# Patch transformer block with latent attention and top-four routed head attention

A Trainium2 kernel in raw Bass, and a series of changes to it. Each change is traced through the code, then its result is given.

The kernel embeds 16 patches plus a class token for 128 images, runs a first attention on rotated queries and latent keys and values, and then a second attention in which each image uses four of sixteen heads chosen by a router. Five engine programs run side by side, and semaphores alone order them: the tensor engine multiplies into eight PSUM banks, the scalar engine and the DVE copy banks out and do the softmax, GpSimd does elementwise work and the final indirect loads, and the sync engine loads and stores. The first attention loops over `NU` units with double-buffered `kx`, `p1` and `p1T`. The second loops over `NV` rounds of `PU` pairs, gathering tokens into `xg` with one-hot matmuls, projecting them with each tile's head weights and storing `o2` rows to DRAM. The large tile `r3` is reused, so `xg`, `q2` and `k2` lie over earlier queries, keys and latents.

## The inputs

The reference program's inputs, by name, type and shape:

~~~text
x: float32 [128, 3, 64, 64]
cls_tok: float32 [1, 1, 256]
L0_tok_W: float32 [256, 768]
L0_tok_b: float32 [256]
L0_tok_pos_emb: float32 [16, 256]
L0_attn_wq: float32 [256, 256]
L0_attn_wk_a: float32 [64, 256]
L0_attn_wk_b: float32 [256, 64]
L0_attn_wv_a: float32 [64, 256]
L0_attn_wv_b: float32 [256, 64]
L0_attn_wo: float32 [256, 256]
L0_ffn_Wq: float32 [256, 1024]
L0_ffn_bq: float32 [1024]
L0_ffn_Wk: float32 [256, 1024]
L0_ffn_bk: float32 [1024]
L0_ffn_Wv: float32 [256, 1024]
L0_ffn_bv: float32 [1024]
L0_ffn_Wr: float32 [256, 16]
L0_ffn_br: float32 [16]
L0_ffn_Wo: float32 [256, 256]
L0_ffn_bo: float32 [256]
~~~

## The kernel

This version passes the check below. Parts that the changes do not touch are left out, as marked.

~~~python
from contextlib import ExitStack
import concourse.bass as bass
from concourse import mybir
ALU = mybir.AluOpType
ACT = mybir.ActivationFunctionType
AX_X = mybir.AxisListType.X
F32 = mybir.dt.float32
F16 = mybir.dt.float16
I32 = mybir.dt.int32
P = 128
B = 128
D = 256
KT = D // P
NPATCH = 16
NTOK = NPATCH + 1
PDIM = 768
PKT = PDIM // P
NH1, HD1 = 16, 16
NE, HD2 = 16, 64
NSLOT = 4
EPS = 1e-5
BANK = 512
QROW = 32
IPG = P // QROW
NGRP = B // IPG
CHUNKS = [[0]] + [[4 * c + 1 + i for i in range(4)] for c in range(NPATCH // 4)]
UG = 2
UI = UG * IPG
NU = NGRP // UG
HH = NH1 // 2
ROWH = HH * NTOK
TP = 4
TU = 16
PU = TP * TU
GU = PU // IPG
NV = -(-(B * NSLOT + NE * (TP - 1)) // TP // TU)
NTILE = NV * TU
NPAIR = NTILE * TP
XS, WS = 16.0, 64.0
CONSTS = {}
_at = 0
CST_FIRST = 0
for _name, _n in (("ident", P), ("own_head", HH), ("even", 1), ("odd", 1), ("eps", 1), ("eps_scaled", 1), ("cos", D), ("sin", D),
                  ("before", P), ("one", P), ("tri", NE * NE), ("tile_starts", B // TP), ("pair", NPAIR),
                  ("row", 2), ("slot", NSLOT * NE), ("br", NE)):
    CONSTS[_name] = (_at, _at + _n)
    _at += _n
    if _name == "sin":
        CST_FIRST = _at
NCONST = _at
def free(ap, *dims):
    return bass.AP(ap.tensor, ap.offset, [tuple(ap.ap[0])] + [tuple(d) for d in dims])
def flat(ap):
    return ap.rearrange("p a b -> p (a b)")
def build(nc, a, out, pair_rows):
    with ExitStack() as ctx:
        def sb(name, cols, dt=F32):
            return ctx.enter_context(nc.sbuf_tensor(name, [P, cols], dt))
        def sem(name):
            return ctx.enter_context(nc.semaphore(name))
# ... lines 61 to 81 left out
        oT = qr
        kr = r3[:, 4352:8704].rearrange("p (f n) -> p f n", f=2)
        lat = r3[:, 8704:8704 + B * QROW]
        p1 = lat[:, 0:2048].rearrange("p (u b q) -> p u b q", u=2, b=32)
        p1T = lat[:, 2048:4096].rearrange("p (u b q) -> p u b q", u=2, b=32)
        xg = r3[:, 0:8192].bitcast(F16).rearrange("p (u k n) -> p u k n", u=2, k=2 * KT)
        q2 = r3[0:HD2, 8192:8192 + 2 * PU * NTOK].rearrange("p (u n) -> p u n", u=2)
        k2 = r3[0:HD2, 10368:10368 + 2 * PU * NTOK].rearrange("p (u n) -> p u n", u=2)
        h = sb("h", NTOK * D)[:, :].rearrange("p (n d) -> p n d", n=NTOK)
        wh = sb("wh", KT * NE * 192, F16)[:, :].rearrange("p (k e d) -> p k e d", k=KT, e=NE)
        wl = sb("wl", KT * NE * 192, F16)[:, :].rearrange("p (k e d) -> p k e d", k=KT, e=NE)
        wb = sb("wb", NE * 192, F16)[:, :].rearrange("p (e d) -> p e d", e=NE)
        ones = sb("ones", P, F16)
        ident16 = sb("ident16", P, F16)
        pairs_of = sb("pairs_of", NPAIR, F16)
        cst = sb("cst", NCONST)
        wq = sb("wq", KT * 2 * D)[:, :].rearrange("p (k t d) -> p k t d", k=KT, t=2)
        wlat = sb("wlat", KT * P)[:, :].rearrange("p (k d) -> p k d", k=KT)
        wk = sb("wk", 2 * D)[:, :].rearrange("p (t d) -> p t d", t=2)
# ... lines 101 to 121 left out
        ps = ctx.enter_context(nc.psum_tensor("ps", [P, 8 * BANK], F32))
        def bank(i, lo=0, hi=BANK):
            return ps[:, i * BANK + lo:i * BANK + hi]
        def const(name):
            lo, hi = CONSTS[name]
            return cst[:, lo:hi]
        ident = const("ident")
        ld = {n: sem(f"ld_{n}") for n in
              ("tokw", "x0_0", "x0_1", "x0_2", "x0_3", "x1", "x2", "x3", "cst", "cst_rest", "cls", "pos0", "pos1", "tokb", "wq", "wlat", "wk", "wv",
               "wo1", "wo2", "wr", "bo", "w0", "w1", "w2", "w3", "w4", "w5")}
        ps_clear = sem("ps_clear")
        lat_clear = sem("lat_clear")
        p1_clear = sem("p1_clear")
        hb_ready = sem("hb_ready")
        embedded = sem("embedded")
        h_ready = sem("h_ready")
        st_ready = sem("st_ready")
        mv_ready = sem("mv_ready")
        sd_ready = sem("sd_ready")
# ... lines 141 to 188 left out
        head_col = sem("head_col")
        head_row = sem("head_row")
        heads_ready = sem("heads_ready")
        pairs_ready = sem("pairs_ready")
        idx_ready = sem("idx_ready")
        hbo_ready = sem("hbo_ready")
        xg_clear = sem("xg_clear")
        p2_clear = sem("p2_clear")
        fill_done = sem("fill_done")
        fill_act = sem("fill_act")
        fill_dve = sem("fill_dve")
        qk_done = sem("qk_done")
        q2_ready = sem("q2_ready")
        k2_ready = sem("k2_ready")
# ... lines 203 to 221 left out
        def turned_pairs(c):
            return sum(-(-len(x) // 2) for x in CHUNKS[:c + 1])
        NPROJ = 4 * len(CHUNKS)
        HALF_PROJ = NPROJ // 2
        NFILL = 9
        FILL_ACT = [0, 2, 4, 6, 8]
        FILL_DVE = [1, 3, 5, 7]
        QK_ROUNDS = [range(0, 6), range(6, 11), range(11, TU)]
        TCOL = TP * NTOK
        block = ctx.enter_context(nc.Block())
        @block.sync
        def _(sp):
            def load(name, dst, src):
                sp.dma_start(dst, src).then_inc(ld[name], 16)
            load("cls", h[:, 0, :], a["cls"].partition_broadcast(P))
            load("tokw", tokw, a["tokw"])
            def patches(i):
                load(f"x0_{i}", xT[:, 0, :, P * i:P * i + P], a["x"][0, :, :, P * i:P * i + P])
# ... lines 240 to 258 left out
            load("bo", bo[:, :], a["bo"].partition_broadcast(P))
            sp.wait_ge(lat_in, len(CHUNKS))
            sp.wait_ge(proj_in, NPROJ)
            for s in range(4):
                load(f"w{s}", wst[:, s, :], a["w"][s])
            for s in range(2):
                sp.wait_ge(w_low, s + 1)
                load(f"w{4 + s}", wst[:, s, :], a["w"][4 + s])
            for v in range(NV):
                sp.wait_ge(o2_ready, v + 1)
                rows = pair_rows[v * PU:(v + 1) * PU, :].rearrange("(g j) (q d) -> j q g d", j=IPG, q=NTOK)
                for j in range(IPG):
                    sp.dma_start(rows[j, 0:16], o2[QROW * j:QROW * j + 16, v % 2]).then_inc(o2_stored[v % 2], 16)
                for j in range(IPG):
                    sp.dma_start(rows[j, 16:17], o2[QROW * j + 16:QROW * j + 17, v % 2])\
                        .then_inc(o2_stored[v % 2], 16)
            for c in CHUNKS:
                sp.wait_ge(y_ready, c[-1] + 1)
                sp.dma_start(out[:, c[0]:c[-1] + 1, :], h[:, c[0]:c[-1] + 1, :]).then_inc(stored, 16)
            sp.wait_ge(stored, 16 * len(CHUNKS))
        @block.gpsimd
        def _(pool):
# ... lines 281 to 283 left out
            def bias(n):
                pool.tensor_tensor(h[:, n, :], h[:, n, :], tokb[:, :], ALU.add).then_inc(hb_ready, 1)
            def rotate(w, i):
                pool.tensor_tensor(w[:, 0, :], w[:, 0, :], const("cos"), ALU.mult).then_inc(turning, 1)
                pool.tensor_tensor(w[:, 1, :], w[:, 1, :], const("sin"), ALU.mult).then_inc(turning, 1)
                pool.wait_ge(turning, 2 * i + 2)
                pool.tensor_tensor(w[:, 0, :], w[:, 0, :], w[:, 1, :], ALU.add).then_inc(rotated, 1)
            for n in CHUNKS[1]:
                bias(n)
# ... lines 293 to 302 left out
            def expand(u):
                if u >= 2:
                    pool.wait_ge(s_done, u - 1)
                pool.tensor_tensor(
                    free(kx[:, u % 2, 0, :], (ROWH, UI), (NTOK, HH), (1, NTOK)),
                    free(kr[:, 0, UI * NTOK * u:], (NTOK, UI), (0, HH), (1, NTOK)),
                    free(const("own_head"), (0, UI), (1, HH), (0, NTOK)), ALU.mult).then_inc(kx0_ready, 1)
            def normalise(u):
                pool.wait_ge(rinv_ready, u + 1)
                pool.tensor_tensor(p1[:, u % 2, :, 0:NTOK], p1[:, u % 2, :, 0:NTOK],
                                   free(rinv[:, u % 2, :], (1, 32), (0, NTOK)), ALU.mult).then_inc(norm_done, 1)
            pool.wait_ge(proj_act, HALF_PROJ)
            pool.wait_ge(proj_dve, HALF_PROJ)
            pool.wait_ge(embedded, NPATCH)
            expand(0)
            expand(1)
            pool.wait_ge(v_in, NGRP // 4)
            pool.memset(p1, 0.0).then_inc(p1_clear, 1)
            for u in range(NU):
                if u + 2 < NU:
                    expand(u + 2)
                normalise(u)
            pool.wait_ge(wo1_done, NTOK)
            pool.memset(xg, 0.0).then_inc(xg_clear, 1)
            pool.memset(p2, 0.0).then_inc(p2_clear, 1)
            pool.wait_ge(ld["bo"], 16)
            pool.wait_ge(xs_ready, NTOK)
            for n in range(NTOK):
                pool.tensor_tensor(h[:, n, :], h[:, n, :], bo[:, :], ALU.add).then_inc(hbo_ready, 1)
            for i in range(2):
                pool.wait_ge(o2_stored[i], len(range(i, NV, 2)) * 8 * 16)
            pool.wait_ge(idx_ready, 1)
            for s in range(NSLOT):
                pool.indirect_dma_start(og[:, s, :], None, pair_rows,
                                        bass.IndirectOffsetOnAxis(ap=idx[:, s:s + 1], axis=0))\
                    .then_inc(og_ready[s], 16)
        @block.scalar
        def _(act):
            def turned(c, k):
                i = (turned_pairs(c - 1) if c else 0) + k
                act.wait_ge(xn_turned, i + 1)
                if c >= 2:
                    act.wait_ge(proj_in, 4 * (c - 2) + 2)
                    act.wait_ge(lat_in, c - 1)
                n = min(2, len(CHUNKS[c]) - 2 * k) * P
                nc.scalar.activation(free(xnT[:, c % 2, 0, 2 * P * k:], (512, KT), (1, n)),
                                     free(bank(2 + k), (256, KT), (1, n)), ACT.Copy).then_inc(xnT_ready, 1)
            def project_out(r):
                act.wait_ge(proj_in, r + 1)
                chunk = CHUNKS[r // 4]
                nc.scalar.activation(free((qr if r % 4 < 2 else kr)[:, r % 2, chunk[0]:], (1, len(chunk)), (NTOK, B)),
                                     free(bank(4 + r % 4), (P, len(chunk)), (1, P)), ACT.Copy).then_inc(proj_act, 1)
            act.wait_ge(ld["cst"], 16)
            act.wait_ge(lat_clear, 1)
            def deviation(n):
                act.wait_ge(mv_ready, n + 1)
                nc.scalar.activation(sd[:, n:n + 1], mv[:, n, 1:2], ACT.Sqrt, bias=const("eps")).then_inc(sd_ready, 1)
            def latents_out(c):
                chunk = CHUNKS[c]
                act.wait_ge(lat_in, c + 1)
                for g in range(UG):
                    nc.scalar.activation(
                        free(lat[:, chunk[0] + P * g:], (1, len(chunk)), (QROW * UI, NU), (QROW, IPG)),
                        free(bank(2, g), (P, len(chunk)), (UI, NU), (UG, IPG)), ACT.Copy).then_inc(lat_ready, 1)
            deviation(0)
            for c in range(1, len(CHUNKS) + 1):
# ... lines 369 to 382 left out
            def v1_out(r):
                act.wait_ge(v_in, r + 1)
                nc.scalar.activation(free(v1[:, 2 * r, :], (1, BANK)), bank(4 + r % 4), ACT.Copy).then_inc(v_act, 1)
            def expand(u):
                if u >= 2:
                    act.wait_ge(s_done, u - 1)
                for e in range(HH):
                    lo = CONSTS["own_head"][0] + e
                    nc.scalar.activation(free(kx[:, u % 2, 1, e * NTOK:], (ROWH, UI), (1, NTOK)),
                                         free(kr[:, 1, UI * NTOK * u:], (NTOK, UI), (1, NTOK)), ACT.Copy,
                                         scale=cst[:, lo:lo + 1]).then_inc(kx1_ready, 1)
# ... lines 394 to 403 left out
            def odd_heads(u):
                act.wait_ge(pv_done, IPG * (u + 1))
                if u >= 1:
                    act.wait_ge(oT_ready, 2 * u)
                nc.scalar.activation(free(odd_part[:, 0, :], (136, 2), (NTOK, UI), (1, NTOK)),
                                     free(bank(4 + 2 * (u % 2), NTOK), (2 * NTOK, 2), (P, UI), (1, NTOK)),
                                     ACT.Copy, scale=const("odd")).then_inc(odd_ready, 1)
            def split_high(s):
                act.wait_ge(ld[f"w{s}"], 16)
                dst = free(wh[:, s // 2, NE // 2 * (s % 2), :] if s < 4 else wb[:, NE // 2 * (s - 4), :], (1, 1536))
                nc.scalar.activation(dst, wst[:, s % 4, :], ACT.Copy, scale=WS).then_inc(w_high, 1)
            for i in range(NU + 3):
# ... lines 416 to 426 left out
                if i % 2 == 0 and 2 <= i < 14:
                    split_high(i // 2 - 1)
            nc.scalar.activation(ident16[:, :], ident, ACT.Copy).then_inc(small, 1)
            for i in range(NTOK + 1):
                if i < NTOK:
# ... lines 432 to 435 left out
                if i >= 1:
# ... lines 437 to 439 left out
                    if n >= 2:
                        act.wait_ge(xl_ready, n - 1)
                    nc.scalar.activation(xs[:, n % 2, :], h[:, n, :], ACT.Identity, bias=shift[:, n:n + 1],
                                         scale=rstd[:, at:at + 1]).then_inc(xs_ready, 1)
                    act.wait_ge(xs_ready, n + 1)
                    nc.scalar.activation(xh[:, n, :], xs[:, n % 2, :], ACT.Copy).then_inc(xh_ready, 1)
            nc.scalar.activation(warm[:, :], const("eps"), ACT.Exp).then_inc(small, 1)
            act.wait_ge(nmax_ready, 1)
            nc.scalar.activation(rt[:, 32:48], rt[:, 0:16], ACT.Exp, bias=rt[:, 16:17],
                                 accum_out=rt[:, 17:18]).then_inc(rexp_done, 1)
            act.wait_ge(xg_clear, 1)
            def fill_out(v, f):
                at = NFILL * v + f
                act.wait_ge(fill_done, at + 1)
                if v >= 2 and f == 0:
                    act.wait_ge(v2_in, 2 * (v - 1))
                    act.wait_ge(qk_done, 3 * (v - 1))
                if f < 8:
                    dst = free(xg[:, v % 2, f // 2, 8 * (f % 2):], (QROW, PU), (1, 8))
                    src = free(bank(at % 2), (1, PU), (PU, 8))
                else:
                    dst = free(xg[:, v % 2, 0, NPATCH:], (PU * QROW, 4), (QROW, PU))
                    src = free(bank(at % 2), (PU, 4), (1, PU))
                nc.scalar.activation(dst, src, ACT.Copy).then_inc(fill_act, 1)
            def q_out(v, r):
                act.wait_ge(qk_done, 3 * v + r + 1)
                if v >= 2:
                    act.wait_ge(s2_done, v - 1)
                lo, n = QK_ROUNDS[r][0] * TCOL, TCOL * len(QK_ROUNDS[r])
                nc.scalar.activation(q2[:, v % 2, lo:lo + n], bank(2 + (3 * v + r) % 2, 0, n)[0:HD2], ACT.Copy,
                                     scale=1 / (XS * WS)).then_inc(q2_ready, 1)
            def v_out(v, f):
                act.wait_ge(v2_in, 2 * v + f + 1)
                if v >= 2:
                    act.wait_ge(pv2_done, IPG * (v - 1))
                nc.scalar.activation(free(v2[:, v % 2, 8 * f, :], (1, BANK)), bank(4), ACT.Copy,
                                     scale=1 / (XS * WS)).then_inc(v2_ready, 1)
# ... lines 477 to 479 left out
                def next_fill(f):
                    if v + 1 < NV:
                        fill_out(v + 1, f)
# ... lines 483 to 501 left out
        def _(dve):
            dve.memset(ps[:, 0:4 * BANK], 0.0).then_inc(ps_clear, 1)
            dve.memset(ones[:, :], XS).then_inc(small, 1)
            def norm_stats(n):
                if n:
# ... lines 507 to 513 left out
            def norm_out(n):
# ... lines 515 to 520 left out
                dve.tensor_scalar(xn[:, n % 8, :], h[:, n, :], mv[:, n, 0:1], rstd[:, n:n + 1],
                                  ALU.subtract, ALU.mult).then_inc(xn_ready, 1)
            def project_out(r):
                dve.wait_ge(proj_in, r + 1)
                chunk = CHUNKS[r // 4]
                dve.tensor_copy(free((qr if r % 4 < 2 else kr)[:, r % 2, chunk[0]:], (1, len(chunk)), (NTOK, B)),
                                free(bank(4 + r % 4), (P, len(chunk)), (1, P))).then_inc(proj_dve, 1)
# ... lines 528 to 542 left out
            project_out(4 * (len(CHUNKS) - 1) + 3)
            def v_out(r):
                dve.wait_ge(v_in, r + 1)
                dve.tensor_copy(free(v1[:, 2 * r, :], (1, BANK)), bank(4 + r % 4)).then_inc(v_dve, 1)
            for r in range(1, 8, 2):
                v_out(r)
            def scores(u):
                return free(bank(2 * (u % 2)), (BANK, 2), (NTOK, 16), (1, NTOK))
            def split_low(s):
                dve.wait_ge(w_high, s + 1)
                if s < 4:
                    dst = free(wl[:, s // 2, NE // 2 * (s % 2), :], (1, 1536))
                    high = free(wh[:, s // 2, NE // 2 * (s % 2), :], (1, 1536))
                    src = wst[:, s % 4, :]
                else:
                    dst = high = free(wb[QROW:2 * QROW, NE // 2 * (s - 4), :], (1, 1536))
                    src = wst[QROW:2 * QROW, s % 4, :]
                dve.scalar_tensor_tensor(out=dst, in0=src, scalar=WS, in1=high, op0=ALU.mult, op1=ALU.subtract)\
                    .then_inc(w_low, 1)
            def soft_in(u):
                dve.wait_ge(s_done, u + 1)
                dve.tensor_reduce(mx[:, u % 2, :], scores(u), AX_X, ALU.max).then_inc(mx_ready, 1)
                dve.wait_ge(mx_ready, u + 1)
                if u >= 2:
                    dve.wait_ge(p1T_ready, u - 1)
                dve.tensor_tensor(free(p1[:, u % 2], (512, 2), (32, 16), (1, NTOK)), scores(u),
                                  free(mx[:, u % 2, :], (16, 2), (1, 16), (0, NTOK)),
                                  ALU.subtract).then_inc(sub_done, 1)
            dve.wait_ge(p1_clear, 1)
            for i in range(NU + 3):
                if 2 <= i < NU + 2:
                    u = i - 2
                    dve.wait_ge(norm_done, u + 1)
                    if u >= 2:
                        dve.wait_ge(pv_done, IPG * (u - 1))
                    dve.transpose(free(p1T[:, u % 2], (1, 1024)), free(p1[:, u % 2], (1, 1024)))\
                        .then_inc(p1T_ready, 1)
                if i < NU:
                    soft_in(i)
                if i == 0:
                    v_out(9)
                    v_out(11)
                if 1 <= i < NU + 1:
                    u = i - 1
                    dve.wait_ge(exp_done, u + 1)
                    dve.tensor_reduce(rs[:, u % 2, :], p1[:, u % 2, :, 0:NTOK], AX_X, ALU.add).then_inc(rs_ready, 1)
                    dve.wait_ge(rs_ready, u + 1)
                    if u >= 2:
                        dve.wait_ge(norm_done, u - 1)
                    dve.reciprocal(rinv[:, u % 2, :], rs[:, u % 2, :]).then_inc(rinv_ready, 1)
                if i == 1:
                    v_out(13)
                    v_out(15)
                    dve.wait_ge(v_in, NGRP // 2)
                if i >= 3:
                    u = i - 3
                    dve.wait_ge(odd_ready, u + 1)
                    for f in range(2):
                        dve.scalar_tensor_tensor(
                            out=free(oT[:, f, UI * NTOK * u:], (NTOK, UI), (1, NTOK)),
                            in0=free(bank(4 + 2 * (u % 2), 2 * NTOK * f), (P, UI), (1, NTOK)),
                            scalar=const("even"),
                            in1=free(odd_part[:, f, :], (NTOK, UI), (1, NTOK)),
                            op0=ALU.mult, op1=ALU.add).then_inc(oT_ready, 1)
                if i % 2 == 1 and 3 <= i < 15:
                    split_low(i // 2 - 1)
            def residual(n):
                dve.wait_ge(wo1_done, n + 1)
                dve.tensor_tensor(h[:, n, :], bank(n % 4, 0, D), h[:, n, :], ALU.add).then_inc(h2_ready, 1)
            def moments(n):
                dve.wait_ge(h2_ready, n + 1)
                dve.bn_stats(stats[:, NTOK + n, :], h[:, n, :]).then_inc(st2_ready, 1)
            def spread(n):
                dve.wait_ge(st2_ready, n + 1)
                dve.bn_aggr(mv[:, NTOK + n, :], stats[:, NTOK + n, :]).then_inc(mv2_ready, 1)
            def scale(n):
                dve.wait_ge(sd2_ready, n + 1)
                dve.reciprocal(rstd[:, NTOK + n:NTOK + n + 1], sd[:, NTOK + n:NTOK + n + 1]).then_inc(rstd2_ready, 1)
            def shift_of(n):
                dve.wait_ge(rstd2_ready, n + 1)
                dve.scalar_tensor_tensor(out=shift[:, n:n + 1], in0=mv[:, NTOK + n, 0:1], scalar=-1.0,
                                         in1=rstd[:, NTOK + n:NTOK + n + 1], op0=ALU.mult, op1=ALU.mult)\
                    .then_inc(shift_ready, 1)
            def low_half(n):
                dve.wait_ge(xh_ready, n + 1)
                dve.tensor_tensor(xl[:, n, :], xs[:, n % 2, :], xh[:, n, :], ALU.subtract).then_inc(xl_ready, 1)
            for n in range(NTOK + 2):
                if n < NTOK:
                    residual(n)
                if 1 <= n <= NTOK:
                    scale(n - 1)
                if n < NTOK:
                    moments(n)
                if 1 <= n <= NTOK:
                    shift_of(n - 1)
                if n < NTOK:
                    spread(n)
                if n >= 2:
                    low_half(n - 2)
            steps = [0]
            def step(ins):
                steps[0] += 1
                ins.then_inc(route, 1)
                dve.wait_ge(route, steps[0])
            logits, nmax, total, ex = rt[:, 0:16], rt[:, 16:17], rt[:, 17:18], rt[:, 32:48]
            dist, chosen, slot, count = rt[:, 48:64], rt[:, 64:80], rt[:, 80:96], rt[:, 96:112]
            tiles, base, place, end = rt[:, 112:128], rt[:, 128:144], rt[:, 144:160], rt[:, 160:176]
            rank, inv, head, at_slot = rt[:, 176:192], rt[:, 192:193], rt[:, 193:195], rt[:, 196:200]
            in_head, passed = rt[:, 200:216], rt[:, 216:248]
            starts = rt[:, 256:768]
            sq1, sq2, sl = rt[:, 256:512], rt[:, 512:768], rt[:, 768:832]
            hot = rt[:, 832:832 + NPAIR]
            own = ((1, NE), (0, NE))
            other = ((0, NE), (1, NE))
            square = ((NE, NE), (1, NE))
# ... lines 658 to 664 left out
            step(dve.scalar_tensor_tensor(out=logits, in0=bank(6, 0, NE), scalar=1 / (NTOK * XS),
                                          in1=const("br"), op0=ALU.mult, op1=ALU.add))
            dve.tensor_reduce(nmax, logits, AX_X, ALU.max, negate=True).then_inc(nmax_ready, 1)
            dve.wait_ge(rexp_done, 1)
            step(dve.reciprocal(inv, total))
# ... lines 670 to 674 left out
            step(dve.tensor_reduce(rank, free(sq1, *square), AX_X, ALU.add))
            dve.tensor_scalar(chosen, rank, float(NSLOT), None, ALU.is_lt).then_inc(mask_ready, 1)
            dve.wait_ge(mask_ready, 1)
            step(dve.tensor_tensor(free(sq1, *square), free(chosen, *other), tri, ALU.mult))
# ... lines 679 to 683 left out
            step(dve.tensor_tensor(free(starts, (most, NE), (1, most)), free(count, (1, NE), (0, most)),
                                   free(const("tile_starts"), (0, NE), (1, most)), ALU.is_gt))
            step(dve.tensor_reduce(tiles, free(starts, (most, NE), (1, most)), AX_X, ALU.add))
            step(dve.tensor_tensor(free(sq1, *square), free(tiles, *other), tri, ALU.mult))
            step(dve.tensor_reduce(base, free(sq1, *square), AX_X, ALU.add))
            step(dve.tensor_tensor(end, base, tiles, ALU.add))
            by_tile = ((NE, 2), (1, NE))
            step(dve.tensor_tensor(free(passed, *by_tile), free(end, (0, 2), (1, NE)),
                                   free(const("row"), (1, 2), (0, NE)), ALU.is_le))
            step(dve.tensor_reduce(head, free(passed, *by_tile), AX_X, ALU.add))
            dve.tensor_scalar(head, head, float(NE - 1), None, ALU.min).then_inc(head_col, 1)
            step(dve.scalar_tensor_tensor(out=place, in0=base, scalar=float(TP), in1=in_head,
                                          op0=ALU.mult, op1=ALU.add))
            step(dve.tensor_tensor(place, place, chosen, ALU.mult))
            by_slot = ((NE, NSLOT), (1, NE))
            step(dve.tensor_tensor(free(sl, *by_slot), free(slot, (0, NSLOT), (1, NE)),
# ... lines 700 to 702 left out
            step(dve.tensor_reduce(at_slot, free(sl, *by_slot), AX_X, ALU.add))
            dve.tensor_copy(idx[:, :], at_slot).then_inc(idx_ready, 1)
            def one_hot(lo, hi):
                for s in range(NSLOT):
                    if s == 0:
                        step(dve.tensor_scalar(hot[:, lo:hi], const("pair")[:, lo:hi], at_slot[:, 0:1], None,
                                               ALU.is_equal))
                    else:
                        last = s == NSLOT - 1
                        ins = dve.scalar_tensor_tensor(
                            out=pairs_of[:, lo:hi] if last else hot[:, lo:hi], in0=const("pair")[:, lo:hi],
                            scalar=at_slot[:, s:s + 1], in1=hot[:, lo:hi], op0=ALU.is_equal, op1=ALU.add)
                        if last:
                            ins.then_inc(pairs_ready, 1)
                        else:
                            step(ins)
            one_hot(0, 2 * PU)
            dve.wait_ge(head_row, 1)
            dve.tensor_copy(heads[0:1, :], bank(7, 64, 64 + NTILE)[0:1]).then_inc(heads_ready, 1)
            dve.wait_ge(xg_clear, 1)
            dve.wait_ge(p2_clear, 1)
            def fill_out(v, f):
                at = NFILL * v + f
                dve.wait_ge(fill_done, at + 1)
                if v >= 2 and f == 1:
                    dve.wait_ge(v2_in, 2 * (v - 1))
                    dve.wait_ge(qk_done, 3 * (v - 1))
                dve.tensor_copy(free(xg[:, v % 2, f // 2, 8 * (f % 2):], (QROW, PU), (1, 8)),
                                free(bank(at % 2), (1, PU), (PU, 8))).then_inc(fill_dve, 1)
            def k_out(v, r):
                dve.wait_ge(qk_done, 3 * v + r + 1)
                if v >= 2:
                    dve.wait_ge(s2_done, v - 1)
                lo, n = QK_ROUNDS[r][0] * TCOL, TCOL * len(QK_ROUNDS[r])
                dve.tensor_scalar(k2[:, v % 2, lo:lo + n], bank(2 + (3 * v + r) % 2, 0, n)[HD2:P], 1 / (XS * WS),
                                  None, ALU.mult).then_inc(k2_ready, 1)
            def scores2():
                return free(bank(5), (NTOK, GU), (1, NTOK))
            def soft_in(v):
                dve.wait_ge(s2_done, v + 1)
                dve.tensor_reduce(mx[:, v % 2, 0:GU], scores2(), AX_X, ALU.max).then_inc(mx2_ready, 1)
                dve.wait_ge(mx2_ready, v + 1)
                if v >= 2:
                    dve.wait_ge(p2T_ready, v - 1)
                dve.tensor_tensor(p2[:, v % 2, :, 0:NTOK], scores2(), free(mx[:, v % 2, :], (1, GU), (0, NTOK)),
                                  ALU.subtract).then_inc(sub2_done, 1)
            def soft_out(v):
                dve.wait_ge(exp2_done, v + 1)
                if v >= 2:
                    dve.wait_ge(pv2_done, IPG * (v - 1))
                dve.transpose(free(p2T[:, v % 2], (1, 512)), free(p2[:, v % 2], (1, 512))).then_inc(p2T_ready, 1)
                dve.tensor_reduce(rs[:, v % 2, 0:GU], p2[:, v % 2, :, 0:NTOK], AX_X, ALU.add).then_inc(rs2_ready, 1)
                dve.wait_ge(rs2_ready, v + 1)
                if v >= 2:
                    dve.wait_ge(o2_ready, v - 1)
                dve.reciprocal(rinv[:, v % 2, 0:GU], rs[:, v % 2, 0:GU]).then_inc(rinv2_ready, 1)
            def head_out(v):
                dve.wait_ge(pv2_done, IPG * (v + 1))
                dve.wait_ge(rinv2_ready, v + 1)
                if v >= 2:
                    dve.wait_ge(o2_stored[v % 2], v // 2 * 8 * 16)
                dve.tensor_tensor(o2[:, v % 2], free(bank(6), (HD2, GU), (1, HD2)),
                                  free(rinv[:, v % 2, :], (1, GU), (0, HD2)), ALU.mult).then_inc(o2_ready, 1)
            for f in FILL_DVE:
                fill_out(0, f)
            for v in range(NV):
                def next_fill(f):
                    if v + 1 < NV:
                        fill_out(v + 1, f)
                k_out(v, 0)
                k_out(v, 1)
                next_fill(1)
                k_out(v, 2)
                if v == 0:
                    one_hot(2 * PU, NPAIR)
                next_fill(3)
                soft_in(v)
                next_fill(5)
                soft_out(v)
                next_fill(7)
                if v >= 1:
# ... lines 784 to 789 left out
            for n in range(NTOK):
                dve.wait_ge(wo2_done, n + 1)
                dve.wait_ge(hbo_ready, n + 1)
                dve.tensor_tensor(h[:, n, :], bank(2 + n % 2, 0, D), h[:, n, :], ALU.add).then_inc(y_ready, 1)
        @block.tensor
        def _(pe):
# ... lines 796 to 804 left out
            def turn(c, k):
                pe.wait_ge(xn_ready, CHUNKS[c][min(2 * k + 1, len(CHUNKS[c]) - 1)] + 1)
                if c >= 1 and k == 0:
                    pe.wait_ge(lat_ready, UG * c)
# ... lines 809 to 815 left out
            def project(r, moving, weights, kts):
                if r >= 4:
                    pe.wait_ge(proj_dve if r % 2 else proj_act, (r - 4) // 2 + 1)
                n = P * len(CHUNKS[r // 4])
                for k in range(kts):
                    mm = pe.matmul(bank(4 + r % 4, 0, n), weights(k)[:, P * (r % 2):P * (r % 2) + P], moving(k),
                                   start=k == 0, stop=k == kts - 1)
                mm.then_inc(proj_in, 1)
# ... lines 824 to 836 left out
            def keys(c):
                if c == 0:
                    pe.wait_ge(rotated, 3)
                pe.wait_ge(lat_ready, UG * (c + 1))
                latents = lambda k: free(lat[:, CHUNKS[c][0]:], (1, len(CHUNKS[c])), (QROW, B))
                project(4 * c + 2, latents, lambda k: wk[:, 0, :], 1)
                project(4 * c + 3, latents, lambda k: wk[:, 0, :], 1)
# ... lines 844 to 861 left out
            def scores(u):
                pe.wait_ge(kx0_ready, u + 1)
                pe.wait_ge(kx1_ready, HH * (u + 1))
                if u >= 2:
                    pe.wait_ge(sub_done, u - 1)
                for f in range(2):
                    for i in range(UI):
                        j, at = QROW * (i % IPG), i // IPG * ROWH
                        img = UI * u + UG * (i % IPG) + i // IPG
                        mm = pe.matmul(bank(2 * (u % 2) + f, at, at + ROWH)[j:j + NTOK],
                                       qr[:, f, NTOK * img:NTOK * img + NTOK],
                                       kx[:, u % 2, f, ROWH * i:ROWH * i + ROWH], start=True, stop=True)
                mm.then_inc(s_done, 1)
# ... lines 875 to 893 left out
            for r in range(NGRP // 2):
# ... lines 895 to 902 left out
                for i in range(2):
                    g = 2 * r + i
                    mm = pe.matmul(bank(4 + r % 4, D * i, D * i + D), lat[:, P * g:P * g + P], wv[:, :],
                                   start=True, stop=True)
                mm.then_inc(v_in, 1)
            pe.wait_ge(v_act, NGRP // 4)
            pe.wait_ge(v_dve, NGRP // 4)
            for u in range(NU):
                if u + 2 < NU:
# ... lines 912 to 916 left out
            def sum_tokens(n):
                pe.wait_ge(xl_ready, n + 1)
                for k in range(KT):
                    for x in (xh, xl):
                        mm = pe.matmul(bank(4 + k, 0, P), x[:, n, P * k:P * k + P], ident16[:, :],
                                       start=n == 0 and x is xh, stop=n == NTOK - 1 and x is xl)
                return mm
            for n in range(NTOK + 3):
                if n < NTOK:
                    if n >= 4:
                        pe.wait_ge(h2_ready, n - 3)
                    for k in range(KT):
                        mm = pe.matmul(bank(n % 4, 0, D), free(oT[:, k, n:], (NTOK, B)), wo1[:, k, :],
                                       start=k == 0, stop=k == KT - 1)
                    mm.then_inc(wo1_done, 1)
                if n >= 3:
                    mm = sum_tokens(n - 3)
# ... lines 934 to 938 left out
            mm.then_inc(logits_done, 1)
            pe.wait_ge(mask_ready, 1)
            chosen = rt[:, 64:80]
            pe.matmul(bank(6, 32, 32 + NE), const("before"), chosen, start=True, stop=True).then_inc(ranks_done, 1)
            pe.matmul(bank(7, 0, NE), const("one"), chosen, start=True, stop=True).then_inc(ranks_done, 1)
            pe.wait_ge(head_col, 1)
            for i in range(2):
                lo, n = P * i, min(P, NTILE - P * i)
                mm = pe.matmul(bank(7, 64 + lo, 64 + lo + n)[0:1], rt[:, 193 + i:194 + i], ident[:, 0:n],
                               start=True, stop=True)
            mm.then_inc(head_row, 1)
            def gather(v, f):
                at = NFILL * v + f
                if v == 2 and f == 0:
                    pe.wait_ge(pairs_ready, 2)
                if at >= 2:
                    prev = (at - 2) % NFILL
                    w = (at - 2) // NFILL
                    if prev in FILL_ACT:
                        pe.wait_ge(fill_act, len(FILL_ACT) * w + FILL_ACT.index(prev) + 1)
                    else:
                        pe.wait_ge(fill_dve, len(FILL_DVE) * w + FILL_DVE.index(prev) + 1)
                jobs = [(f // 2, 8 * (f % 2) + i) for i in range(8)] if f < 8 else [(k, NPATCH) for k in range(4)]
                for i, (k, n) in enumerate(jobs):
                    x = (xh, xl)[k // KT]
                    lo = P * (k % KT)
                    mm = pe.matmul(bank(at % 2, PU * i, PU * i + PU), x[:, n, lo:lo + P],
                                   pairs_of[:, PU * v:PU * v + PU], start=True, stop=True)
                mm.then_inc(fill_done, 1)
            def gathered(v):
                pe.wait_ge(fill_act, len(FILL_ACT) * (v + 1))
                pe.wait_ge(fill_dve, len(FILL_DVE) * (v + 1))
            TERMS = [(k, w, x) for k in range(KT) for w, x in ((wh, 0), (wl, 0), (wh, 1))]
            def qk(v, r, head):
                at = 3 * v + r
                if at >= 2:
# ... lines 975 to 980 left out
                                  free(xg[:, v % 2, KT * x + k, TP * QROW * t:], (QROW, TP), (1, NTOK)),
                                  start=m == 0, stop=False)
                    mm = pe.matmul(dst, flat(wb[:, bass.ds(head[t], 1), 0:P]), ones[:, 0:TCOL], start=False, stop=True)
                mm.then_inc(qk_done, 1)
            def v_of(v, f, head):
                at = 2 * v + f
                if at >= 1:
                    pe.wait_ge(v2_ready, at)
                for i in range(8):
                    g = 8 * f + i
                    e = head[g * IPG // TP]
                    dst = bank(4, HD2 * i, HD2 * i + HD2)
                    for m, (k, w, x) in enumerate(TERMS):
# ... lines 994 to 997 left out
            def scores2(v):
                pe.wait_ge(q2_ready, 3 * (v + 1))
                pe.wait_ge(k2_ready, 3 * (v + 1))
                if v >= 1:
                    pe.wait_ge(sub2_done, v)
                for p in range(PU):
                    j, at = QROW * (p % IPG), p // IPG * NTOK
                    mm = pe.matmul(bank(5, at, at + NTOK)[j:j + NTOK], q2[:, v % 2, NTOK * p:NTOK * p + NTOK],
                                   k2[:, v % 2, NTOK * p:NTOK * p + NTOK], start=True, stop=True)
                mm.then_inc(s2_done, 1)
# ... lines 1008 to 1021 left out
            def heads_of(v):
                _, head = nc.values_load_multi_w_load_instructions(
                    heads[0:1, TU * v:TU * v + TU], engines=(mybir.EngineType.PE,), min_val=0, max_val=NE - 1,
                    skip_runtime_bounds_check_because="a count of heads, and no more than NE - 1")
                return head
# ... lines 1027 to 1030 left out
                def next_fill(f):
                    if v + 1 < NV:
                        gather(v + 1, f)
                def last_weigh(j):
                    if v >= 1:
                        weigh2(v - 1, j)
# ... lines 1037 to 1054 left out
            pe.wait_ge(ld["wo2"], 16)
            pe.wait_ge(og2_ready, NSLOT)
            for n in range(NTOK + 1):
                if n < NTOK:
# ... lines 1059 to 1072 left out
def constants(np, br):
    part = np.arange(P)
    tab = np.zeros((P, NCONST), np.float32)
    def put(name, value):
        lo, hi = CONSTS[name]
        tab[:, lo:hi] = value
    put("ident", np.eye(P))
    put("before", part[:, None] < part[None, :])
    put("one", 1.0)
    put("tri", (np.arange(NE)[None, :] < np.arange(NE)[:, None]).reshape(1, -1))
    put("tile_starts", np.arange(B // TP)[None, :] * TP)
    put("pair", np.arange(NPAIR)[None, :])
    put("row", part[:, None] + P * np.arange(2)[None, :])
    put("own_head", part[:, None] // HD1 == np.arange(HH)[None, :])
    put("even", (part[:, None] // HD1) % 2 == 0)
    put("odd", (part[:, None] // HD1) % 2 == 1)
    inverse = (1.0 / 10000.0 ** (np.arange(0, HD1, 2, dtype=np.float32) / HD1)).astype(np.float32)
    feature = np.arange(D)
    angle = (feature // HD1).astype(np.float32) * inverse[(feature % HD1) // 2]
# ... lines 1092 to 1098 left out
def kernel(**inputs):
# ... lines 1100 to 1104 left out
    def tiled(w):
        return np.ascontiguousarray(w.reshape(-1, P, w.shape[1]).transpose(1, 0, 2))
# ... lines 1107 to 1136 left out
    aps = {n: nc.dram_tensor(f"in_{n}", v.shape, mb.dt.from_np(v.dtype), kind="ExternalInput").ap()
           for n, v in arrays.items()}
    out = nc.dram_tensor("out", (B, NTOK, D), F32, kind="ExternalOutput").ap()
    pair_rows = nc.dram_tensor("pair_rows", (NPAIR, NTOK * HD2), F32, kind="Internal").ap()
# ... lines 1141 to 1144 left out
~~~

## The check

Each version is built for the chip and then run in the instruction-level simulator with its race detector on. The run must end, and the outputs must be finite and agree with the reference within bounds. A version can fail by a data race (a PSUM bank conflict among them), a semaphore race, a deadlock, NaN or inf, wrong values, a read of memory that it has not written, or a refusal by the build. The simulator fills memory that was never written with NaN and refuses most reads of bytes that still belong to an earlier tile.

## Change 1, to the kernel above

~~~diff
--- before.py
+++ after.py
@@ -29,8 +29,8 @@
 NU = NGRP // UG
 HH = NH1 // 2
 ROWH = HH * NTOK
-TP = 4
-TU = 16
+TP = 8
+TU = 8
 PU = TP * TU
 GU = PU // IPG
 NV = -(-(B * NSLOT + NE * (TP - 1)) // TP // TU)
@@ -42,7 +42,7 @@
 CST_FIRST = 0
 for _name, _n in (("ident", P), ("own_head", HH), ("even", 1), ("odd", 1), ("eps", 1), ("eps_scaled", 1), ("cos", D), ("sin", D),
                   ("before", P), ("one", P), ("tri", NE * NE), ("tile_starts", B // TP), ("pair", NPAIR),
-                  ("row", 2), ("slot", NSLOT * NE), ("br", NE)):
+                  ("row", 1), ("slot", NSLOT * NE), ("br", NE)):
     CONSTS[_name] = (_at, _at + _n)
     _at += _n
     if _name == "sin":
@@ -91,7 +91,7 @@
         wh = sb("wh", KT * NE * 192, F16)[:, :].rearrange("p (k e d) -> p k e d", k=KT, e=NE)
         wl = sb("wl", KT * NE * 192, F16)[:, :].rearrange("p (k e d) -> p k e d", k=KT, e=NE)
         wb = sb("wb", NE * 192, F16)[:, :].rearrange("p (e d) -> p e d", e=NE)
-        ones = sb("ones", P, F16)
+        ones = sb("ones", max(P, TP * NTOK), F16)
         ident16 = sb("ident16", P, F16)
         pairs_of = sb("pairs_of", NPAIR, F16)
         cst = sb("cst", NCONST)
@@ -226,7 +226,7 @@
         NFILL = 9
         FILL_ACT = [0, 2, 4, 6, 8]
         FILL_DVE = [1, 3, 5, 7]
-        QK_ROUNDS = [range(0, 6), range(6, 11), range(11, TU)]
+        QK_ROUNDS = [range(0, 3), range(3, 6), range(6, TU)]
         TCOL = TP * NTOK
         block = ctx.enter_context(nc.Block())
         @block.sync
@@ -647,8 +647,8 @@
             logits, nmax, total, ex = rt[:, 0:16], rt[:, 16:17], rt[:, 17:18], rt[:, 32:48]
             dist, chosen, slot, count = rt[:, 48:64], rt[:, 64:80], rt[:, 80:96], rt[:, 96:112]
             tiles, base, place, end = rt[:, 112:128], rt[:, 128:144], rt[:, 144:160], rt[:, 160:176]
-            rank, inv, head, at_slot = rt[:, 176:192], rt[:, 192:193], rt[:, 193:195], rt[:, 196:200]
-            in_head, passed = rt[:, 200:216], rt[:, 216:248]
+            rank, inv, head, at_slot = rt[:, 176:192], rt[:, 192:193], rt[:, 193:194], rt[:, 196:200]
+            in_head, passed = rt[:, 200:216], rt[:, 216:232]
             starts = rt[:, 256:768]
             sq1, sq2, sl = rt[:, 256:512], rt[:, 512:768], rt[:, 768:832]
             hot = rt[:, 832:832 + NPAIR]
@@ -687,10 +687,8 @@
             step(dve.tensor_tensor(free(sq1, *square), free(tiles, *other), tri, ALU.mult))
             step(dve.tensor_reduce(base, free(sq1, *square), AX_X, ALU.add))
             step(dve.tensor_tensor(end, base, tiles, ALU.add))
-            by_tile = ((NE, 2), (1, NE))
-            step(dve.tensor_tensor(free(passed, *by_tile), free(end, (0, 2), (1, NE)),
-                                   free(const("row"), (1, 2), (0, NE)), ALU.is_le))
-            step(dve.tensor_reduce(head, free(passed, *by_tile), AX_X, ALU.add))
+            step(dve.tensor_scalar(passed, end, const("row"), None, ALU.is_le))
+            step(dve.tensor_reduce(head, passed, AX_X, ALU.add))
             dve.tensor_scalar(head, head, float(NE - 1), None, ALU.min).then_inc(head_col, 1)
             step(dve.scalar_tensor_tensor(out=place, in0=base, scalar=float(TP), in1=in_head,
                                           op0=ALU.mult, op1=ALU.add))
@@ -733,7 +731,7 @@
                 dve.wait_ge(qk_done, 3 * v + r + 1)
                 if v >= 2:
                     dve.wait_ge(s2_done, v - 1)
-                lo, n = QK_ROUNDS[r][0] * TCOL, TCOL * len(QK_ROUNDS[r])
+                lo, n = QK_ROUNDS[r][0] * 136, 136 * len(QK_ROUNDS[r])
                 dve.tensor_scalar(k2[:, v % 2, lo:lo + n], bank(2 + (3 * v + r) % 2, 0, n)[HD2:P], 1 / (XS * WS),
                                   None, ALU.mult).then_inc(k2_ready, 1)
             def scores2():
@@ -773,8 +771,6 @@
                 k_out(v, 1)
                 next_fill(1)
                 k_out(v, 2)
-                if v == 0:
-                    one_hot(2 * PU, NPAIR)
                 next_fill(3)
                 soft_in(v)
                 next_fill(5)
@@ -942,11 +938,8 @@
             pe.matmul(bank(6, 32, 32 + NE), const("before"), chosen, start=True, stop=True).then_inc(ranks_done, 1)
             pe.matmul(bank(7, 0, NE), const("one"), chosen, start=True, stop=True).then_inc(ranks_done, 1)
             pe.wait_ge(head_col, 1)
-            for i in range(2):
-                lo, n = P * i, min(P, NTILE - P * i)
-                mm = pe.matmul(bank(7, 64 + lo, 64 + lo + n)[0:1], rt[:, 193 + i:194 + i], ident[:, 0:n],
-                               start=True, stop=True)
-            mm.then_inc(head_row, 1)
+            pe.matmul(bank(7, 64, 64 + NTILE)[0:1], rt[:, 193:194], ident[:, 0:NTILE], start=True, stop=True)\
+                .then_inc(head_row, 1)
             def gather(v, f):
                 at = NFILL * v + f
                 if v == 2 and f == 0:
@@ -1082,7 +1075,7 @@
     put("tri", (np.arange(NE)[None, :] < np.arange(NE)[:, None]).reshape(1, -1))
     put("tile_starts", np.arange(B // TP)[None, :] * TP)
     put("pair", np.arange(NPAIR)[None, :])
-    put("row", part[:, None] + P * np.arange(2)[None, :])
+    put("row", part[:, None])
     put("own_head", part[:, None] // HD1 == np.arange(HH)[None, :])
     put("even", (part[:, None] // HD1) % 2 == 0)
     put("odd", (part[:, None] // HD1) % 2 == 1)
~~~

The change makes tiles of eight pairs, eight to a round, computes `head` in one column, writes 136 for `TCOL` in `k_out`, and drops the call `one_hot(2 * PU, NPAIR)`. Two things are to be checked: whether each group in `QK_ROUNDS` fits one bank and `k_out` covers its columns, and whether `pairs_of` and `pairs_ready` are complete for every `gather` that depends on them.

`TCOL = TP * NTOK` is 8 × 17 = 136, the literal in `k_out`. The groups of `QK_ROUNDS` hold 3, 3 and 2 tiles, which is 408, 408 and 272 columns, each within the 512 of `BANK`. `k_out` starts at 0, 408 and 816 and ends at 1088, which is `PU * NTOK`. This place holds.

`one_hot` increments `pairs_ready` once, at its last slot. The one call left, `one_hot(0, 2 * PU)`, writes columns 0–127 of 640. Rounds 0 and 1 of `gather` read exactly those. At `if v == 2 and f == 0:` the tensor engine executes `pe.wait_ge(pairs_ready, 2)` with the count at 1, and no instruction adds another.

Two rounds of `NFILL` = 9 leave `fill_done` at 18, while the scalar engine's `fill_out(2, 0)` needs 19. The remaining `qk` work is behind the stuck wait, so the DVE stops in `k_out`, the sync engine waits for `o2_ready` and GpSimd for `o2_stored`. Columns 128–639 of `pairs_of` are also unwritten, but the wait precedes their read.

Verdict: it deadlocks.

Result: the version deadlocked.

~~~text
DeadlockException: Deadlock detected!
simulate(): machine quiescent with 6 timeline(s) still parked — deadlock:
  Core 0: PE is stuck at I-4920 (EventSemaphore, just before kernel.py:958): pairs_ready (Sem188) is 1 and must be >= 2. Everything found on this core that adds to it has run; DVE I-1895 (TensorScalarPtr, kernel.py:710) is the last in program order.
  Core 0: ACT is stuck at I-839 (EventSemaphore, just before kernel.py:463): fill_done (Sem193) is 18 and must be >= 19. PE I-4928 (Matmult, kernel.py:958) would add 1, but comes 8 instructions after I-4920, where PE is stuck; 71 more instructions would add to it.
[cut]
~~~

## Change 2, to the kernel above

~~~diff
--- before.py
+++ after.py
@@ -29,8 +29,8 @@
 NU = NGRP // UG
 HH = NH1 // 2
 ROWH = HH * NTOK
-TP = 4
-TU = 16
+TP = 8
+TU = 8
 PU = TP * TU
 GU = PU // IPG
 NV = -(-(B * NSLOT + NE * (TP - 1)) // TP // TU)
@@ -42,7 +42,7 @@
 CST_FIRST = 0
 for _name, _n in (("ident", P), ("own_head", HH), ("even", 1), ("odd", 1), ("eps", 1), ("eps_scaled", 1), ("cos", D), ("sin", D),
                   ("before", P), ("one", P), ("tri", NE * NE), ("tile_starts", B // TP), ("pair", NPAIR),
-                  ("row", 2), ("slot", NSLOT * NE), ("br", NE)):
+                  ("row", 1), ("slot", NSLOT * NE), ("br", NE)):
     CONSTS[_name] = (_at, _at + _n)
     _at += _n
     if _name == "sin":
@@ -91,7 +91,7 @@
         wh = sb("wh", KT * NE * 192, F16)[:, :].rearrange("p (k e d) -> p k e d", k=KT, e=NE)
         wl = sb("wl", KT * NE * 192, F16)[:, :].rearrange("p (k e d) -> p k e d", k=KT, e=NE)
         wb = sb("wb", NE * 192, F16)[:, :].rearrange("p (e d) -> p e d", e=NE)
-        ones = sb("ones", P, F16)
+        ones = sb("ones", max(P, TP * NTOK), F16)
         ident16 = sb("ident16", P, F16)
         pairs_of = sb("pairs_of", NPAIR, F16)
         cst = sb("cst", NCONST)
@@ -226,7 +226,7 @@
         NFILL = 9
         FILL_ACT = [0, 2, 4, 6, 8]
         FILL_DVE = [1, 3, 5, 7]
-        QK_ROUNDS = [range(0, 6), range(6, 11), range(11, TU)]
+        QK_ROUNDS = [range(0, 3), range(3, 6), range(6, TU)]
         TCOL = TP * NTOK
         block = ctx.enter_context(nc.Block())
         @block.sync
@@ -580,8 +580,9 @@
                 if i < NU:
                     soft_in(i)
                 if i == 0:
-                    v_out(9)
-                    v_out(11)
+                    v_out(13)
+                    v_out(15)
+                    dve.wait_ge(v_in, NGRP // 2)
                 if 1 <= i < NU + 1:
                     u = i - 1
                     dve.wait_ge(exp_done, u + 1)
@@ -590,10 +591,6 @@
                     if u >= 2:
                         dve.wait_ge(norm_done, u - 1)
                     dve.reciprocal(rinv[:, u % 2, :], rs[:, u % 2, :]).then_inc(rinv_ready, 1)
-                if i == 1:
-                    v_out(13)
-                    v_out(15)
-                    dve.wait_ge(v_in, NGRP // 2)
                 if i >= 3:
                     u = i - 3
                     dve.wait_ge(odd_ready, u + 1)
@@ -604,7 +601,7 @@
                             scalar=const("even"),
                             in1=free(odd_part[:, f, :], (NTOK, UI), (1, NTOK)),
                             op0=ALU.mult, op1=ALU.add).then_inc(oT_ready, 1)
-                if i % 2 == 1 and 3 <= i < 15:
+                if i % 2 == 0 and 2 <= i < 14:
                     split_low(i // 2 - 1)
             def residual(n):
                 dve.wait_ge(wo1_done, n + 1)
@@ -647,8 +644,8 @@
             logits, nmax, total, ex = rt[:, 0:16], rt[:, 16:17], rt[:, 17:18], rt[:, 32:48]
             dist, chosen, slot, count = rt[:, 48:64], rt[:, 64:80], rt[:, 80:96], rt[:, 96:112]
             tiles, base, place, end = rt[:, 112:128], rt[:, 128:144], rt[:, 144:160], rt[:, 160:176]
-            rank, inv, head, at_slot = rt[:, 176:192], rt[:, 192:193], rt[:, 193:195], rt[:, 196:200]
-            in_head, passed = rt[:, 200:216], rt[:, 216:248]
+            rank, inv, head, at_slot = rt[:, 176:192], rt[:, 192:193], rt[:, 193:194], rt[:, 196:200]
+            in_head, passed = rt[:, 200:216], rt[:, 216:232]
             starts = rt[:, 256:768]
             sq1, sq2, sl = rt[:, 256:512], rt[:, 512:768], rt[:, 768:832]
             hot = rt[:, 832:832 + NPAIR]
@@ -687,10 +684,8 @@
             step(dve.tensor_tensor(free(sq1, *square), free(tiles, *other), tri, ALU.mult))
             step(dve.tensor_reduce(base, free(sq1, *square), AX_X, ALU.add))
             step(dve.tensor_tensor(end, base, tiles, ALU.add))
-            by_tile = ((NE, 2), (1, NE))
-            step(dve.tensor_tensor(free(passed, *by_tile), free(end, (0, 2), (1, NE)),
-                                   free(const("row"), (1, 2), (0, NE)), ALU.is_le))
-            step(dve.tensor_reduce(head, free(passed, *by_tile), AX_X, ALU.add))
+            step(dve.tensor_scalar(passed, end, const("row"), None, ALU.is_le))
+            step(dve.tensor_reduce(head, passed, AX_X, ALU.add))
             dve.tensor_scalar(head, head, float(NE - 1), None, ALU.min).then_inc(head_col, 1)
             step(dve.scalar_tensor_tensor(out=place, in0=base, scalar=float(TP), in1=in_head,
                                           op0=ALU.mult, op1=ALU.add))
@@ -942,11 +937,8 @@
             pe.matmul(bank(6, 32, 32 + NE), const("before"), chosen, start=True, stop=True).then_inc(ranks_done, 1)
             pe.matmul(bank(7, 0, NE), const("one"), chosen, start=True, stop=True).then_inc(ranks_done, 1)
             pe.wait_ge(head_col, 1)
-            for i in range(2):
-                lo, n = P * i, min(P, NTILE - P * i)
-                mm = pe.matmul(bank(7, 64 + lo, 64 + lo + n)[0:1], rt[:, 193 + i:194 + i], ident[:, 0:n],
-                               start=True, stop=True)
-            mm.then_inc(head_row, 1)
+            pe.matmul(bank(7, 64, 64 + NTILE)[0:1], rt[:, 193:194], ident[:, 0:NTILE], start=True, stop=True)\
+                .then_inc(head_row, 1)
             def gather(v, f):
                 at = NFILL * v + f
                 if v == 2 and f == 0:
@@ -1082,7 +1074,7 @@
     put("tri", (np.arange(NE)[None, :] < np.arange(NE)[:, None]).reshape(1, -1))
     put("tile_starts", np.arange(B // TP)[None, :] * TP)
     put("pair", np.arange(NPAIR)[None, :])
-    put("row", part[:, None] + P * np.arange(2)[None, :])
+    put("row", part[:, None])
     put("own_head", part[:, None] // HD1 == np.arange(HH)[None, :])
     put("even", (part[:, None] // HD1) % 2 == 0)
     put("odd", (part[:, None] // HD1) % 2 == 1)
~~~

The change makes tiles of eight pairs with a one-column `head`, replaces `v_out(9)` and `v_out(11)` by `v_out(13)` and `v_out(15)` at iteration 0, and runs `split_low` one iteration earlier. Two things are to be checked: whether `split_low` can wait on `w_high` there without a circular wait, and whether the DVE's `v_out` calls supply every `v_dve` count and `v1` slot needed.

The moved `split_low(s)` stands at DVE iteration 2s + 2 and waits for `w_high` at s + 1. The scalar engine's `split_high(s)` stands under the same test, `if i % 2 == 0 and 2 <= i < 14:`, and itself waits for a weight load. Loads `w0` to `w3` do not depend on `w_low`. `w4` and `w5` need it at 1 and 2, from DVE iterations 2 and 4, and are used at scalar iterations 10 and 12. The loads therefore make no circle, and the first `split_low` is at iteration 2.

The DVE does not get that far. Before the loop `v_out` runs for rounds 1, 3, 5 and 7, four `v_dve` increments. At iteration 0 come only `v_out(13)` and `v_out(15)`, a total of 6 against `pe.wait_ge(v_dve, NGRP // 4)`, which is 8.

Round 13 reuses round 9's bank 5, and round 9 has no copy. If the tensor engine waits for a fifth count before round 13, only `v_out(13)` can give it, and that waits for `v_in` at 14, from round 13. If it does not wait, it stops at 6 of 8.

Verdict: it deadlocks.

Result: the version deadlocked.

~~~text
DeadlockException: Deadlock detected!
simulate(): machine quiescent with 55 timeline(s) still parked — deadlock:
  core 0 I-1359: parked on SemWait { wait: SyncWait { sync_type: semaphore, id: 148, ant_name: Some("v_in"), wait_mode: sem_ge_imm, wait_value: Some(14), wait_reg: None }, receive_overhead_ns: 7 }
  core 0 I-1361: parked on DeviceAcquire { device: Engine { engine: DVE, component: WAIT_STAGE }, role: OTHER, parts: DeviceParts { mask: 65535, mode: 0 } }
  core 0 I-1363: parked on DeviceAcquire { device: Engine { engine: DVE, component: WAIT_STAGE }, role: OTHER, parts: DeviceParts { mask: 65535, mode: 0 } }
  core 0 I-232: parked on SemWait { wait: SyncWait { sync_type: semaphore, id: 158, ant_name: Some("rinv_ready"), wait_mode: sem_ge_imm, wait_value: Some(1), wait_reg: None }, receive_overhead_ns: 35 }
[cut]
~~~

## Change 3, to the kernel above

~~~diff
--- before.py
+++ after.py
@@ -29,8 +29,8 @@
 NU = NGRP // UG
 HH = NH1 // 2
 ROWH = HH * NTOK
-TP = 4
-TU = 16
+TP = 8
+TU = 8
 PU = TP * TU
 GU = PU // IPG
 NV = -(-(B * NSLOT + NE * (TP - 1)) // TP // TU)
@@ -41,8 +41,8 @@
 _at = 0
 CST_FIRST = 0
 for _name, _n in (("ident", P), ("own_head", HH), ("even", 1), ("odd", 1), ("eps", 1), ("eps_scaled", 1), ("cos", D), ("sin", D),
-                  ("before", P), ("one", P), ("tri", NE * NE), ("tile_starts", B // TP), ("pair", NPAIR),
-                  ("row", 2), ("slot", NSLOT * NE), ("br", NE)):
+                  ("before", P), ("one", P), ("tri", NE * NE), ("tile_starts", NE), ("pair", NPAIR),
+                  ("row", 1), ("slot", NSLOT * NE), ("br", NE)):
     CONSTS[_name] = (_at, _at + _n)
     _at += _n
     if _name == "sin":
@@ -91,7 +91,7 @@
         wh = sb("wh", KT * NE * 192, F16)[:, :].rearrange("p (k e d) -> p k e d", k=KT, e=NE)
         wl = sb("wl", KT * NE * 192, F16)[:, :].rearrange("p (k e d) -> p k e d", k=KT, e=NE)
         wb = sb("wb", NE * 192, F16)[:, :].rearrange("p (e d) -> p e d", e=NE)
-        ones = sb("ones", P, F16)
+        ones = sb("ones", TP * NTOK, F16)
         ident16 = sb("ident16", P, F16)
         pairs_of = sb("pairs_of", NPAIR, F16)
         cst = sb("cst", NCONST)
@@ -226,7 +226,7 @@
         NFILL = 9
         FILL_ACT = [0, 2, 4, 6, 8]
         FILL_DVE = [1, 3, 5, 7]
-        QK_ROUNDS = [range(0, 6), range(6, 11), range(11, TU)]
+        QK_ROUNDS = [range(0, 3), range(3, 6), range(6, TU)]
         TCOL = TP * NTOK
         block = ctx.enter_context(nc.Block())
         @block.sync
@@ -647,8 +647,8 @@
             logits, nmax, total, ex = rt[:, 0:16], rt[:, 16:17], rt[:, 17:18], rt[:, 32:48]
             dist, chosen, slot, count = rt[:, 48:64], rt[:, 64:80], rt[:, 80:96], rt[:, 96:112]
             tiles, base, place, end = rt[:, 112:128], rt[:, 128:144], rt[:, 144:160], rt[:, 160:176]
-            rank, inv, head, at_slot = rt[:, 176:192], rt[:, 192:193], rt[:, 193:195], rt[:, 196:200]
-            in_head, passed = rt[:, 200:216], rt[:, 216:248]
+            rank, inv, head, at_slot = rt[:, 176:192], rt[:, 192:193], rt[:, 193:194], rt[:, 196:200]
+            in_head, passed = rt[:, 200:216], rt[:, 216:232]
             starts = rt[:, 256:768]
             sq1, sq2, sl = rt[:, 256:512], rt[:, 512:768], rt[:, 768:832]
             hot = rt[:, 832:832 + NPAIR]
@@ -687,10 +687,8 @@
             step(dve.tensor_tensor(free(sq1, *square), free(tiles, *other), tri, ALU.mult))
             step(dve.tensor_reduce(base, free(sq1, *square), AX_X, ALU.add))
             step(dve.tensor_tensor(end, base, tiles, ALU.add))
-            by_tile = ((NE, 2), (1, NE))
-            step(dve.tensor_tensor(free(passed, *by_tile), free(end, (0, 2), (1, NE)),
-                                   free(const("row"), (1, 2), (0, NE)), ALU.is_le))
-            step(dve.tensor_reduce(head, free(passed, *by_tile), AX_X, ALU.add))
+            step(dve.tensor_scalar(passed, end, const("row"), None, ALU.is_le))
+            step(dve.tensor_reduce(head, passed, AX_X, ALU.add))
             dve.tensor_scalar(head, head, float(NE - 1), None, ALU.min).then_inc(head_col, 1)
             step(dve.scalar_tensor_tensor(out=place, in0=base, scalar=float(TP), in1=in_head,
                                           op0=ALU.mult, op1=ALU.add))
@@ -942,11 +940,8 @@
             pe.matmul(bank(6, 32, 32 + NE), const("before"), chosen, start=True, stop=True).then_inc(ranks_done, 1)
             pe.matmul(bank(7, 0, NE), const("one"), chosen, start=True, stop=True).then_inc(ranks_done, 1)
             pe.wait_ge(head_col, 1)
-            for i in range(2):
-                lo, n = P * i, min(P, NTILE - P * i)
-                mm = pe.matmul(bank(7, 64 + lo, 64 + lo + n)[0:1], rt[:, 193 + i:194 + i], ident[:, 0:n],
-                               start=True, stop=True)
-            mm.then_inc(head_row, 1)
+            pe.matmul(bank(7, 64, 64 + NTILE)[0:1], rt[:, 193:194], ident[:, 0:NTILE], start=True, stop=True)\
+                .then_inc(head_row, 1)
             def gather(v, f):
                 at = NFILL * v + f
                 if v == 2 and f == 0:
@@ -1082,7 +1077,7 @@
     put("tri", (np.arange(NE)[None, :] < np.arange(NE)[:, None]).reshape(1, -1))
     put("tile_starts", np.arange(B // TP)[None, :] * TP)
     put("pair", np.arange(NPAIR)[None, :])
-    put("row", part[:, None] + P * np.arange(2)[None, :])
+    put("row", part[:, None])
     put("own_head", part[:, None] // HD1 == np.arange(HH)[None, :])
     put("even", (part[:, None] // HD1) % 2 == 0)
     put("odd", (part[:, None] // HD1) % 2 == 1)
~~~

The change makes tiles of eight pairs, eight to a round, regroups `QK_ROUNDS`, computes `head` in one column, and resizes `tile_starts`, `row` and `ones`. Two things are to be checked: whether `NTILE` is at most `P`, so that one column and one matmul give every tile's head, and whether `tile_starts` with `NE` columns matches the `B // TP` values stored and read.

`NV` comes from 512 + 16 × 7 = 624 places, 78 tiles of eight, hence 10 rounds, 80 tiles and 640 pairs. `row` holds each partition's number, so `dve.tensor_scalar(passed, end, const("row"), None, ALU.is_le)` compares the 16 ends with tile t on partition t, and the reduction leaves t's head in column 193. The DVE's increment of `head_col` releases the matmul of `rt[:, 193:194]` with `ident[:, 0:NTILE]`. That lays 80 values in columns 64–143 of bank 7, the columns that `heads` copies, and its one increment meets `dve.wait_ge(head_row, 1)`. Since 80 is below `P`, every tile is covered.

`B // TP` is 128 // 8 = 16, the value of `NE`. `put` stores 16 starts, 0 to 120, and `starts` uses 256 of its 512 columns; a head with all 128 images needs exactly 16 tiles.

`ones` has 136 columns, the `TCOL` that `qk` reads. The largest round is 408 columns of a 512-column bank. Both `one_hot` calls remain, so `pairs_ready` reaches 2.

Verdict: it passes the check.

Result: the version passed the check.
